# A change to a kernel

A Trainium2 kernel in raw Bass. Each change is traced through the code before it is run; then its result is given, and at the end why.

## The inputs

From the reference program:

~~~python
kernel_name = 'mk_macaron_d2_jaxref_r8_1c71b8'
~~~

The reference program's inputs, by name, type and shape:

~~~text
L0_attn_x: float32 [4, 512, 128]
L0_attn_wq: float32 [128, 128]
L0_attn_bq: float32 [128]
L0_attn_wk: float32 [128, 128]
L0_attn_bk: float32 [128]
L0_attn_wv: float32 [128, 128]
L0_attn_bv: float32 [128]
L0_attn_wo: float32 [128, 128]
L0_attn_bo: float32 [128]
L0_attn_rot_cos: float32 [512, 4]
L0_attn_rot_sin: float32 [512, 4]
L0_ffn_k0: bool [256, 512]
L0_ffn_k1: bool [512, 512]
L0_ffn_k2: bool [512, 128]
L0_ffn_s0: float32 []
L0_ffn_s1: float32 []
L0_ffn_s2: float32 []
L1_attn_W_write: float32 [128, 128]
L1_attn_W_read: float32 [128, 128]
L1_attn_W_beta: float32 [8, 128]
L1_attn_decay: float32 [8]
L1_ffn_Wqkv: float32 [6, 128, 3072]
L1_ffn_q_scale: float32 [6, 64]
L1_ffn_k_scale: float32 [6, 64]
L1_ffn_Wo: float32 [6, 1024, 128]
L1_ffn_ln_g: float32 [6, 128]
L1_ffn_ln_b: float32 [6, 128]
L1_ffn_W1: float32 [6, 128, 682]
L1_ffn_b1: float32 [6, 682]
L1_ffn_W2: float32 [6, 341, 128]
L1_ffn_b2: float32 [6, 128]
~~~

## The kernel

This version passes the check below. Parts that the changes do not touch are left out, as marked.

~~~python
from contextlib import ExitStack
import numpy as np
import concourse.bass as bass
from concourse import mybir
P = 128
F32 = mybir.dt.float32
BF16 = mybir.dt.bfloat16
U8 = mybir.dt.uint8
I32 = mybir.dt.int32
ALU = mybir.AluOpType
ACT = mybir.ActivationFunctionType
AXX = mybir.AxisListType.X
BATCH, SEQ, DIM = 4, 512, 128
# ... lines 14 to 17 left out
DEPTH, HEADS, DH, WIN = 6, 16, 64, 32
INNER = HEADS * DH
PAIRS = HEADS // 2
HALF = DH // 2
WINS = P // WIN
KEYS = 2 * WIN
HALO = WIN
# ... lines 25 to 36 left out
NORMS = 2 * HEADS + TILES
# ... lines 38 to 51 left out
class Step:
    def __init__(self, run, i, k):
        self.k, self.run, self.i = k, run, i
        self.T, self.A, self.B, self.C, self.D = [self.tile(age) for age in range(5)]
        self.chain, self.chain_before = self.chain_at(k), self.chain_at(k - 1)
        self.y, self.cen, self.bc, self.gate, self.up, self.down = [self.rows(at) for at in range(7, 13)]
    def tile(self, age):
        return Tile(self.run, self.i, self.k - age) if 0 <= self.k - age < TOTAL else None
    def rows(self, at):
# ... lines 61 to 86 left out
    for k in range(HEAD_STEPS):
        step(Step(run, 0, k))
    with eng.Fori(0, 2) as i:
        for k in range(HEAD_STEPS, HEAD_STEPS + PERIOD):
            step(Step(run, i, k))
    for k in range(HEAD_STEPS + 2 * PERIOD, ALL_STEPS):
        step(Step(run, 0, k))
def spread(ap, axis, shape):
    return ap.unsqueeze(axis).broadcast_to(shape)
class Semaphores:
    def __init__(self, nc, ctx, stage):
        self.nc, self.ctx, self.stage, self.held = nc, ctx, stage, {}
    def __call__(self, name):
        if name not in self.held:
            self.held[name] = self.ctx.enter_context(self.nc.semaphore(f"{self.stage}_{name}"))
# ... lines 102 to 108 stand in the diff
    final_chain = Step(run, 0, TOTAL + 4).chain
    ctx = ExitStack()
    with ctx:
        def sb(name, shape, dt=F32):
            return ctx.enter_context(nc.sbuf_tensor(f"{tag}_{name}", shape, dt))
        def ps(name, shape):
            return ctx.enter_context(nc.psum_tensor(f"{tag}_{name}", shape, F32))
        w_qk = sb("w_qk", [P, 2, 2 * INNER])
        w_vT = sb("w_vT", [P, PAIRS, DIM])
        w_o = sb("w_o", [P, PAIRS, DIM])
        w_vo = sb("w_vo", [P, 2, 2, PAIRS, DIM])
        w_1 = sb("w_1", [P, 2, 2 * FFB, P])
        w_2 = sb("w_2", [P, 2, FFB, DIM])
        vec = sb("vec", [P, 2, VEC])
        b_h = sb("b_h", [P, 2, 2 * FFB])
        qk_scale = sb("qk_scale", [P, 2, DEPTH, DH])
        rot = sb("rot", [P, 2, 2, TILES, DH])
        rot_l = sb("rot_l", [P, 2, 2, 2, TILES, DH])
# ... lines 127 to 135 left out
        qT = sb("qT", [P, PAIRS, P])
        kT = sb("kT", [P, PAIRS, HALO + SEQ])
        x_tok = sb("x_tok", [P, TILES, 2, DIM])
        probs = sb("probs", [P, HEADS, KEYS])
        neg_max = sb("neg_max", [P, HEADS])
        row_sum = sb("row_sum", [P, HEADS])
        row_inv = sb("row_inv", [P, HEADS])
        pT = sb("pT", [P, 2, HEADS, WIN])
        px = sb("px", [P, 2, WINS, HEADS, WIN])
# ... lines 145 to 167 left out
        ps_t, ps_s = ps_w[:, 0:2, :], ps_w[:, 2:4, :]
        ps_y = ps("ps_y", [P, 512])
        ps_f = ps("ps_f", [P, 512])
        ps_heads = ps_s[:, :, :].rearrange("p a (h k) -> p (a h) k", k=KEYS)
# ... lines 172 to 227 left out
        def _(pe):
            def project(T, which, done):
                for c in range(2):
                    cols = slice(which * INNER + c * 512, which * INNER + (c + 1) * 512)
                    last = nc.tensor.matmul(ps_qk[:, c, :], Z[:, T.col:T.col + P], w_qk[:, T.parity, cols],
                                            start=True, stop=True)
                last.then_inc(done, 1)
            def turn(B, which, done):
                for p in range(PAIRS):
                    last = nc.tensor.transpose(ps_t[:, p // 4, (p % 4) * P:(p % 4 + 1) * P],
                                               qk[:, B.odd, which, p * P:(p + 1) * P], ident[:])
                last.then_inc(done, 1)
            def tokens(B):
                for half in range(2):
                    at = B.col - WIN * (1 - half)
# ... lines 243 to 252 stand in the diff
                        for h in range(2):
                            rows = slice(DH * h, DH * h + DH)
                            last = nc.tensor.matmul(
                                ps_heads[w * WIN:(w + 1) * WIN, h * PAIRS + p, :],
                                qT[rows, p, w * WIN:(w + 1) * WIN], kT[rows, p, col:col + KEYS],
                                start=False, stop=True, skip_group_check=True)
                last.then_inc(pe_s, 1)
            def gather(C):
                for half in range(2):
                    for w in range(WINS):
                        rows = slice(w * WIN, (w + 1) * WIN)
                        last = nc.tensor.matmul(ps_w[:, w, :], x_tok[rows, C.t, half, :],
                                                pT[rows, half].rearrange("p h q -> p (h q)"),
                                                start=half == 0, stop=half == 1)
                last.then_inc(pe_px, 1)
            def output(D, pairs):
                for p in pairs:
                    for h in range(2):
                        last = nc.tensor.matmul(
                            ps_y[:, D.t * P:(D.t + 1) * P].rearrange("p (w q) -> p w q", q=WIN),
                            w_vo[:, D.parity, h, p, :], px[:, D.odd, :, 2 * p + h, :],
                            start=p == 0 and h == 0, stop=p == PAIRS - 1 and h == 1, skip_group_check=True)
                return last
            def merge(layer, parity, quarter):
# ... lines 277 to 280 left out
                rows = slice(DH * (quarter % 2), DH * (quarter % 2) + DH)
                for j in range(4):
                    p = quarter // 2 * 4 + j
                    last = nc.tensor.matmul(ps_f[:, j * P:(j + 1) * P], w_vT[rows, p, :], w_o[rows, p, :],
                                            start=True, stop=True, skip_group_check=True)
# ... lines 286 to 309 left out
            def place_1(s):
# ... lines 311 to 315 left out
                if s.bias():
                    layer, parity = s.bias()
                    pe.wait_ge(w2_in[parity], (layer - parity) * 24 + 48)
                    for i in range(2 * FFB):
                        last = nc.tensor.matmul(ps_f[:, i:i + 1], w_1[:, parity, i, :], vec[:, parity, 1:2],
                                                start=True, stop=True, skip_group_check=True)
                    last.then_inc(pe_bias, 1)
                if s.cen:
# ... lines 324 to 328 left out
                    nc.tensor.matmul(ps_f[:], centre[:], Z[:, s.cen.col:s.cen.col + SEQ], start=True,
# ... lines 330 to 336 left out
            def place_2(s):
# ... lines 338 to 342 left out
                if s.cen:
                    pe.wait_ge(act_cen, s.cen.m + 1)
                    for t in range(TILES):
                        last = nc.tensor.matmul(ps_f[:, t:t + 1], xn_sq[:, t * P:(t + 1) * P], mean_col[:],
                                                start=True, stop=True, skip_group_check=True)
# ... lines 348 to 365 left out
            def broadcast(s):
# ... lines 367 to 371 left out
                for t in range(TILES):
                    last = nc.tensor.transpose(ps_f[:, t * P:(t + 1) * P], rstd[:, t:t + 1].broadcast_to([P, P]), ident[:])
# ... lines 374 to 382 left out
            def step(s):
# ... lines 384 to 426 left out
                if D:
                    output(D, range(last_pairs, PAIRS)).then_inc(pe_y, 1)
# ... lines 429 to 434 left out
            def finish(f, prev):
                pe.wait_ge(dve_y, f.m + 1)
                nc.tensor.matmul(ps_w[:, 0, :], centre[:], Z[:, f.col:f.col + SEQ], start=True, stop=True).then_inc(pe_cen, 1)
                pe.wait_ge(act_cen, f.m + 1)
                for t in range(TILES):
                    last = nc.tensor.matmul(ps_w[:, 1, t:t + 1], xn_sq[:, t * P:(t + 1) * P], mean_col[:],
                                            start=True, stop=True, skip_group_check=True)
# ... lines 442 to 447 left out
                for t in range(TILES):
                    last = nc.tensor.transpose(ps_w[:, 2, t * P:(t + 1) * P], rstd[:, t:t + 1].broadcast_to([P, P]), ident[:])
# ... lines 450 to 465 left out
        def _(act):
# ... lines 467 to 471 left out
            def gathered(C, half):
                pair = slice(2 - 2 * half, 4 - 2 * half)
# ... lines 474 to 567 left out
        def _(dve):
            lower, upper = slice(0, 64), slice(64, P)
# ... lines 570 to 579 left out
            def rotate(T, which):
# ... lines 581 to 583 left out
                cos = spread(rot_l[:, T.parity, which, 0, T.t, :], 1, [P, HEADS, DH])
                nc.vector.tensor_tensor(turned[:, which, 0, :].rearrange("p (h d) -> p h d", d=DH),
                                        flat(ps_qk[:]).rearrange("p (h d) -> p h d", d=DH), cos, ALU.mult)
                swapped = flat(ps_qk[:]).rearrange("p (h two d) -> p h two d", two=2, d=HALF)[:, :, ::-1, :]
                sin = spread(rot_l[:, T.parity, which, 1, T.t, :].rearrange("p (two d) -> p two d", two=2),
                             1, [P, HEADS, 2, HALF])
                nc.vector.tensor_tensor(turned[:, which, 1, :].rearrange("p (h two d) -> p h two d", two=2, d=HALF),
                                        swapped, sin, ALU.mult).then_inc(dve_turn, 1)
            def sum_squares(T, which):
                nc.vector.reduce_sum(sumsq[:, which * HEADS:(which + 1) * HEADS, 0], squares[:, which, :]
                                     .rearrange("p (h d) -> p h d", d=DH), AXX).then_inc(dve_ss, 1)
            def residual(f, D):
                dve.wait_ge(pe_y, D.n + 1)
                for half, at in ((lower, f.col), (upper, f.col + 1)):
                    rows = Z[half, at:at + SEQ]
                    last = nc.vector.tensor_tensor(rows, ps_y[half, :], rows, ALU.add)
                last.then_inc(dve_y, 1)
            def feed(f):
                dve.wait_ge(pe_down, f.m + 1)
                for half, at in ((lower, f.col), (upper, f.col + 1)):
                    rows = Z[half, at:at + SEQ]
                    last = nc.vector.scalar_tensor_tensor(rows, ps_f[half, :], vec[half, f.parity, VEC - 1:VEC], rows,
# ... lines 606 to 624 left out
            def step(s):
                T, A, B, C, D = s.T, s.A, s.B, s.C, s.D
                if C:
                    dve.wait_ge(act_exp, C.n + 1)
                    nc.vector.reduce_sum(row_sum[:], probs[:], AXX).then_inc(dve_sum, 1)
# ... lines 630 to 660 left out
                if s.cen:
                    f = s.cen
                    dve.wait_ge(pe_var, f.m + 1)
                    nc.vector.tensor_scalar(sumsq[:, 2 * HEADS:NORMS, 0], ps_f[:, 0:TILES], EPS, 0.5,
# ... lines 665 to 667 left out
                if s.chain is not None:
# ... lines 669 to 674 left out
                    nc.vector.tensor_reduce(floor[:], sumsq[:], AXX, ALU.max).then_inc(dve_floor, 1)
                if B:
                    dve.wait_ge(pe_s, B.n + 1)
                    nc.vector.tensor_reduce(neg_max[:], ps_heads, AXX, ALU.max, negate=True).then_inc(dve_max, 1)
                if B:
# ... lines 680 to 683 left out
                    nc.vector.tensor_tensor(probs[:].rearrange("p (c h) k -> p h c k", h=2), by_half(ps_heads),
                                            by_half(spread(neg_max[:], 2, [P, HEADS, KEYS])),
# ... lines 686 to 694 left out
            def finish(f, prev):
                dve.wait_ge(pe_var, f.m + 1)
                nc.vector.tensor_scalar(sumsq[:, 2 * HEADS:NORMS, 0], ps_w[:, 1, 0:TILES], EPS, 0.5,
# ... lines 698 to 700 left out
                nc.vector.tensor_reduce(floor[:], sumsq[:], AXX, ALU.max).then_inc(dve_floor, 1)
# ... lines 702 to 718 left out
        def _(pool):
            def fold_scale(layer, parity):
                for which in range(2):
                    scale = qk_scale[:, which, bass.ds(layer, 1), :].rearrange("p a d -> p (a d)")
                    nc.gpsimd.tensor_tensor(rot_l[:, parity, which, 0, :, :], rot[:, which, 0, :, :],
                                            spread(scale, 1, [P, TILES, DH]), ALU.mult)
                    for d in range(2):
                        here = slice(d * HALF, (d + 1) * HALF)
                        there = slice((1 - d) * HALF, (2 - d) * HALF)
                        last = nc.gpsimd.tensor_tensor(rot_l[:, parity, which, 1, :, here], rot[:, which, 1, :, here],
                                                       spread(scale[:, there], 1, [P, TILES, HALF]), ALU.mult)
# ... lines 730 to 736 left out
            def invert_roots(chain, bc):
                pool.wait_ge(act_guess, chain + 1)
                y = bits[:].bitcast(F32)
                for k in range(NEWTONS):
# ... lines 741 to 749 left out
                    if bc and k == NEWTONS - 1:
                        rows = slice(2 * HEADS, NORMS)
                        nc.gpsimd.tensor_tensor(rstd[:], newton[:, rows], y[:, rows], ALU.mult).then_inc(pool_rstd, 1)
# ... lines 753 to 757 left out
            def normalise(A, which):
                pool.wait_ge(pool_add, A.n * 2 + which + 1)
                heads = qk[:, A.odd, which, :].rearrange("p (h d) -> p h d", d=DH)
                inv = inv_norm[:, which * HEADS:(which + 1) * HEADS]
                nc.gpsimd.tensor_tensor(heads, heads, spread(inv, 2, [P, HEADS, DH]), ALU.mult).then_inc(pool_qk, 1)
            def step(s):
# ... lines 764 to 766 left out
                if C:
                    pool.wait_ge(dve_inv, C.n + 1)
                    nc.gpsimd.tensor_tensor(probs[:], probs[:], spread(row_inv[:], 2, [P, HEADS, KEYS]),
# ... lines 770 to 786 left out
def rotary_tables():
    half = np.arange(0, DH, 2, dtype=np.float32)
    inv_freq = (1.0 / np.power(np.float32(10000.0), half / DH)).astype(np.float32)
    t = np.arange(SEQ, dtype=np.float32)
    freqs = (t[:, None] * inv_freq[None, :]).astype(np.float32).astype(np.float64)
    base = ((half + 0.4 * DH) / (1.4 * DH)).astype(np.float64)
    scale = base[None, :] ** ((t[:, None] - SEQ // 2) / (WIN // 2)).astype(np.float64)
    both = lambda a, b: np.concatenate([a, b], -1)
    cos, sin = np.cos(freqs), np.sin(freqs)
    rows = []
    for s in (16.0 * scale, 1.0 / scale):
        rows.append([both(cos * s, cos * s), both(-sin * s, sin * s)])
    rows = np.array(rows).astype(np.float32)
    rows = rows.reshape(2, 2, TILES, P, DH).transpose(3, 0, 1, 2, 4)
    return np.ascontiguousarray(rows.reshape(P, -1))
def window_mask():
    row = np.arange(P)
# ... lines 804 to 833 left out
def layer_norm(nc, run, sem, src, dst, consts, shifted=False, fetch=()):
    tag, base = f"n{run}", run * BATCH
    ident, centre, mean_col, eps = consts["ident"], consts["centre"], consts["mean_col"], consts["eps"]
    with ExitStack() as ctx:
        def sb(name, shape):
            return ctx.enter_context(nc.sbuf_tensor(f"{tag}_{name}", shape, F32))
# ... lines 840 to 852 left out
        def _(pe):
            def centred(b):
                nc.tensor.matmul(ps[:, b, :], centre[:], src[:, cols[b]], start=True, stop=True).then_inc(pe_cen, 1)
# ... lines 856 to 876 left out
        def _(act):
# ... lines 878 to 880 left out
            def root(b):
                act.wait_ge(pe_var, base + b + 1)
                nc.scalar.activation(std[:, b, :], ps_v[:, b, 0:TILES], ACT.Sqrt, bias=eps[:, 0:1]).then_inc(act_std, 1)
# ... lines 884 to 920 left out
def sign_ffn(nc, run, sem, XT, xn, signs, prepare=None):
    tag = f"f{run}"
    w0, w1, w2, s_use = [signs[n] for n in ("w0", "w1", "w2", "s_use")]
    with ExitStack() as ctx:
        def sb(name, shape, dt=F32):
            return ctx.enter_context(nc.sbuf_tensor(f"{tag}_{name}", shape, dt))
        h0, h1 = sb("h0", [P, 2, BLK, SEQ]), sb("h1", [P, 2, BLK, SEQ])
        ps = ctx.enter_context(nc.psum_tensor(f"{tag}_ps", [P, 8, SEQ], F32))
        diff, ready, ready_1 = sem("diff"), sem("ready"), sem("ready_1")
# ... lines 930 to 932 left out
        def _(pe):
# ... lines 934 to 940 left out
            pe.wait_ge(ready, 3)
# ... lines 942 to 963 left out
        def _(act):
# ... lines 965 to 969 left out
            act.wait_ge(ready, 3)
# ... lines 971 to 980 left out
        def _(dve):
            if run == 0:
# ... lines 983 to 985 left out
                nc.vector.tensor_scalar(s_use[:, 0:2], s_in[:, 0:2], 2.0, None, ALU.mult).then_inc(ready, 1)
                nc.vector.tensor_scalar(s_use[:, 2:3], s_in[:, 2:3], 0.5, None, ALU.mult).then_inc(ready, 1)
                dve.wait_ge(diff, 1)
                nc.vector.tensor_scalar(w0[:], w0[:], 2.0, None, ALU.mult).then_inc(ready, 1)
# ... lines 990 to 993 left out
            dve.wait_ge(ready, 3)
# ... lines 995 to 1002 left out
    return dict(k0=sb("f_k0", [P, 2, FF0], U8), k1=sb("f_k1", [P, BLK, FF0], U8), k2=sb("f_k2", [P, BLK, DIM], U8),
                s=sb("f_s", [P, 3]), w0=sb("f_w0", [P, FF0]), w1=sb("f_w1", [P, BLK, FF0]), w2=sb("f_w2", [P, BLK, DIM]),
                s_use=sb("f_s_use", [P, 3]))
# ... lines 1006 to 1022 left out
    return dict(w_in=sb("m_w_in", [P, 2, DIM]), cs=sb("m_cs", [P, 2, D0 // 2]), b_in=sb("m_b_in", [P, 2, 2 * GROUPS]),
                turn=sb("m_turn", [P, 4]), w_v=sb("m_w_v", [P, DIM]), b_v=sb("m_b_v", [P, 1]), w_o=sb("m_w_o", [P, DIM]),
                b_o=sb("m_b_o", [P, 1]), w_r=sb("m_w_r", [P, 2, GROUPS, 32]), b_r=sb("m_b_r", [P, 2, GROUPS]),
                prod=sb("m_prod", [P, 4, 2 * GROUPS, D0 // 2]), shifted=sb("m_shifted", [P, 2 * GROUPS]))
def mixed_prepare(nc, sem, mixed):
    w_in, cs, w_r, b_r, prod, turn = [mixed[n] for n in ("w_in", "cs", "w_r", "b_r", "prod", "turn")]
    products, rotated, biased, ready = [sem(n) for n in ("products", "rotated", "biased", "prepared")]
    def on_vector(dve):
# ... lines 1031 to 1048 left out
        nc.vector.tensor_scalar(w_r[:, 0, :, :], w_r[:, 0, :, :], root, None, ALU.mult).then_inc(ready, 1)
        dve.wait_ge(biased, 1)
        nc.vector.tensor_scalar(b_r[:, 0, :], b_r[:, 0, :], root, None, ALU.mult).then_inc(ready, 1)
        nc.vector.tensor_scalar(b_r[:, 1, :], b_r[:, 1, :], turn[:, 3:4], None, ALU.add).then_inc(ready, 1)
        dve.wait_ge(ready, 3)
    return on_vector
def mixed_attention(nc, tag, XT, xn, consts, mixed):
    ident = consts["ident"]
    w_v, b_v, w_o, b_o, w_r, b_r = [mixed[n] for n in ("w_v", "b_v", "w_o", "b_o", "w_r", "b_r")]
    with ExitStack() as ctx:
        def sb(name, shape, dt=F32):
            return ctx.enter_context(nc.sbuf_tensor(f"{tag}_{name}", shape, dt))
# ... lines 1061 to 1086 left out
        def _(pe):
# ... lines 1088 to 1102 left out
            def scores(s, n, which):
# ... lines 1104 to 1106 left out
                rows = pair_rows(i)[which]
# ... lines 1108 to 1113 left out
            for s in range(MIX_STEPS):
# ... lines 1115 to 1135 left out
                if 0 <= m < UNITS * KB:
# ... lines 1137 to 1142 left out
                    for r in range(QUADS):
                        k = 2 * m + (1 if r < 2 else 0)
                        last = nc.tensor.matmul(ps[32 * r:32 * r + D0 + 1, O_BANK, queries],
                                                V[:, u // J0, QUADS * (u % J0) + r, a, :], pT[:, k % 6, r % 2, queries],
                                                start=a == 0 and half == 0, stop=a == KB - 1,
                                                skip_group_check=True)
# ... lines 1149 to 1194 left out
        def _(dve):
# ... lines 1196 to 1206 left out
            for s in range(MIX_STEPS):
                if s < PAIR_STEPS:
                    u, i = divmod(s, QPAIRS)
                    for r in (2 * (i % 2), 2 * (i % 2) + 1):
                        dve.wait_ge(pe_ring, n + 1)
                        nc.vector.tensor_reduce(neg_max[:, u % 2, i // 2, 32 * r + D0:32 * r + D0 + 1], ps[:, n % RING, :],
                                                AXX, ALU.max, negate=True).then_inc(dve_ring, 1)
# ... lines 1214 to 1251 left out
def mixed_weights(i):
    A = lambda n: np.asarray(i[f"L0_attn_{n}"])
    rows = lambda v: np.broadcast_to(v.reshape(1, -1), (P, v.size))
# ... lines 1255 to 1257 left out
    both = lambda at: np.concatenate([part(A("bq"), at), part(A("bk"), at)], 1)
    of = lambda t: np.where(head[:, 0] > 0, t[d // 2 % (D0 // 2)], np.float32(0))
# ... lines 1260 to 1274 left out
CH, HD = 64, 8
# ... lines 1276 to 1292 left out
    at = USES.index(name)
# ... lines 1294 to 1298 left out
def place(product, quarter):
# ... lines 1300 to 1331 left out
def delta_memory(nc, tag, XT, xn, consts, weights):
    ident = consts["ident"]
    d_w, d_tab, fetched = weights
    with ExitStack() as ctx:
        def sb(name, shape, dt=F32):
            return ctx.enter_context(nc.sbuf_tensor(f"{tag}_{name}", shape, dt))
        def sem(name):
            return ctx.enter_context(nc.semaphore(f"{tag}_{name}"))
        tab, at = {}, 0
# ... lines 1341 to 1350 left out
        at = HD * CH + 2 * CH
# ... lines 1352 to 1357 left out
        sums, rinv = sb("sums", [P, NT * HD]), sb("rinv", [P, NT * HD])
# ... lines 1359 to 1371 left out
        X = sb("X", [P, TILES, HD, SUB])
        XTs = sb("XTs", [P, 2, SEQ])
        U = sb("U", [P, TILES, HD * DD + DD])
        S = sb("S", [P, 2, 2, HQ, SUB])
# ... lines 1376 to 1393 left out
        def _(pe):
# ... lines 1395 to 1408 left out
            def turn_reads(b):
# ... lines 1410 to 1417 left out
                for q in range(2):
                    for t in range(TILES):
                        last = nc.tensor.transpose(ps[:, 4 + q, t * P:(t + 1) * P],
                                                   rk_pad[:, b * TILES + t, q * HQ:(q + 1) * HQ, :].rearrange("p h d -> p (h d)"),
                                                   ident[:])
                last.then_inc(pe_rk, 1)
            def turn_writes(b):
                pe.wait_ge(act_rk, b + 1)
                pe.wait_ge(cleared, 4)
                for t in range(TILES):
                    for q in range(2):
                        last = nc.tensor.transpose(ps[:, 6 + t // 2, (t % 2) * 256 + q * P:(t % 2) * 256 + (q + 1) * P],
                                                   rkT[:, q, b, t * P:(t + 1) * P], ident[:])
                last.then_inc(pe_wk, 1)
            def values(b):
                for t in range(TILES):
                    n = b * TILES + t
                    last = nc.tensor.matmul(ps[:, 4, t * P:(t + 1) * P], xn[:, n * P:(n + 1) * P], w_v,
                                            start=True, stop=True, skip_group_check=True)
# ... lines 1437 to 1441 left out
            def gram_turned(b, t, q):
                for hr in range(HQ):
                    for c in range(2):
                        at = t * P + c * CH
                        last = nc.tensor.matmul(ps[CH * c:CH * c + CH, 4 + hr, (q * TILES + t) * CH:(q * TILES + t + 1) * CH],
                                                keys(b, q, hr, at, CH), keys_beta(b, q, hr, at, CH),
                                                start=True, stop=True, skip_group_check=True)
                return last
            def gram_blocks(b, t, q):
                for hr in range(HQ):
                    for a in range(4):
                        at, col = t * P + a * SUB, (q * TILES + t) * SUB
                        last = nc.tensor.matmul(ps[group(a), 4 + hr, col:col + SUB],
                                                keys_beta(b, q, hr, at, SUB), keys(b, q, hr, at, SUB),
                                                start=True, stop=True, skip_group_check=True)
                return last
            def gram_reads(b, t, q):
                for hr in range(HQ):
                    for c in range(2):
                        at = t * P + c * CH
                        last = nc.tensor.matmul(ps[CH * c:CH * c + CH, 4 + hr, (q * TILES + t) * CH:(q * TILES + t + 1) * CH],
                                                keys(b, q, hr, at, CH), rkT[group(hr), q, b, 1 + at:1 + at + CH],
                                                start=True, stop=True, skip_group_check=True)
                return last
            def first_half(b, t, q):
                for hr in range(HQ):
                    h = q * HQ + hr
                    for c in range(2):
                        g = group(2 * c)
                        last = nc.tensor.matmul(bank(b, "X1", t // 2)[g, (t % 2 * HD + h) * SUB:(t % 2 * HD + h + 1) * SUB],
                                                TT[g, b % 2, hr, q, t, :], R[g, b * TILES + t, h, :],
                                                start=True, stop=True, skip_group_check=True)
                return last
            def coupling(b, t, q):
                for hr in range(HQ):
                    h = q * HQ + hr
                    for c in range(2):
                        src, dst = group(2 * c), group(2 * c + 1)
                        last = nc.tensor.matmul(bank(b, "Y2", t // 2)[dst, (t % 2 * HD + h) * SUB:(t % 2 * HD + h + 1) * SUB],
                                                N_T[src, b % 2, hr, q, t, SUB:2 * SUB], X[src, t, h, :],
                                                start=True, stop=True, skip_group_check=True)
                return last
            def second_half(b, t, q):
                for hr in range(HQ):
                    h = q * HQ + hr
                    for c in range(2):
                        g = group(2 * c + 1)
                        last = nc.tensor.matmul(bank(b, "X2", t // 2)[g, (t % 2 * HD + h) * SUB:(t % 2 * HD + h + 1) * SUB],
                                                TT[g, b % 2, hr, q, t, :], Y[g, t, h, :],
                                                start=True, stop=True, skip_group_check=True)
# ... lines 1492 to 1537 left out
            def turn_solution(b):
# ... lines 1539 to 1541 left out
                for q in range(2):
                    for t in range(TILES):
                        last = nc.tensor.transpose(bank(b + 1, "XT", q)[:, t * P:(t + 1) * P],
                                                   X[:, t, q * HQ:(q + 1) * HQ, :].rearrange("p h d -> p (h d)"), ident[:])
                last.then_inc(pe_ring, 1)
            def state_step(b, n):
                t, rows = n // 2, slice(CH * (n % 2), CH * (n % 2) + CH)
# ... lines 1549 to 1556 left out
                for q in range(2):
                    nc.tensor.matmul(ps[rows, 4, q * 64:(q + 1) * 64], XTs[:, q, n * CH:(n + 1) * CH], S[:, n % 2, q, :, 0:DD],
                                     start=True, stop=True, skip_group_check=True)
                for q in range(2):
                    for hr in range(HQ):
                        g = group(hr)
                        last = nc.tensor.matmul(ps[g, 6, q * CH:(q + 1) * CH], S[g, n % 2, q, hr, :],
                                                wkbT[g, q, b, n * CH:(n + 1) * CH], start=True, stop=True,
                                                skip_group_check=True)
                last.then_inc(pe_s1, 1)
            def value_step(b, n):
                t, rows = n // 2, slice(CH * (n % 2), CH * (n % 2) + CH)
                pe.wait_ge(act_u, CHUNKS * b + n + 1)
                if n < CHUNKS - 1:
                    for q in range(2):
                        for hr in range(HQ):
                            nc.tensor.matmul(ps[group(hr), 5, q * 64:(q + 1) * 64], wk_dw[rows, b * TILES + t, q * HQ + hr, :],
                                             U[rows, t, q * 64:(q + 1) * 64], start=True, stop=True, skip_group_check=True)
                for q in range(2):
                    for hr in range(HQ):
                        h = q * HQ + hr
                        last = nc.tensor.matmul(ps[group(hr), 7, q * CH:(q + 1) * CH], U[rows, t, h * DD:h * DD + SUB],
                                                attnT[rows, b % 2, hr, q, t, :], start=True, stop=True, skip_group_check=True)
# ... lines 1580 to 1585 left out
            def between(b, product, quarter):
                at = place(product, quarter)
# ... lines 1588 to 1607 left out
            def couple_blocks(b, l, quarter):
                g, q = divmod(quarter, 2)
                for t in range(TILES):
                    col = (quarter * TILES + t) * SUB
                    for r in range(2):
                        for c in range(2):
                            rows, out = slice(CH * c, CH * c + CH), CH * (c ^ r)
                            last = nc.tensor.matmul(bank(b, f"W{l}", r)[out:out + CH, col:col + SUB],
                                                    M_T[rows, l % 2, 2 * g + r, q, t, :], T[rows, 2 * g + r, q, t, :],
                                                    start=True, stop=True, skip_group_check=True)
                return last
            def next_inverses(b, l, quarter):
                g, q = divmod(quarter, 2)
                for t in range(TILES):
                    col = (quarter * TILES + t) * SUB
                    for r in range(2):
                        for a in range(4):
                            y = group(traded(r, a))
                            last = nc.tensor.matmul(bank(b, f"T{l}", r)[group(a), col:col + SUB],
                                                    TT[y, b % 2, 2 * g + r, q, t, :], V[y, r, g, q, t, :],
                                                    start=True, stop=True, skip_group_check=True)
# ... lines 1629 to 1665 left out
        def _(act):
# ... lines 1667 to 1686 left out
            def take_values(b, n):
                rows = slice(CH * (n % 2), CH * (n % 2) + CH)
                act.wait_ge(pe_s1, CHUNKS * b + n + 1)
                act.wait_ge(cleared, 4)
                nc.scalar.activation(U[rows, n // 2, 0:HD * DD], ps[rows, 4, 0:HD * DD], ACT.Copy).then_inc(act_u, 1)
# ... lines 1692 to 1695 left out
            def between(b, product, quarter):
                at = place(product, quarter)
# ... lines 1698 to 1735 left out
        def _(dve):
            for b in range(BATCH):
                dve.wait_ge(act_sq, b + 1)
                nc.vector.reduce_sum(sums[:, b * 32:(b + 1) * 32],
                                     sq[:, b * SEQ:(b + 1) * SEQ].rearrange("p (g d) -> p g d", d=DD), AXX).then_inc(dve_sum, 1)
# ... lines 1741 to 1746 left out
            for b in range(BATCH):
                nc.vector.tensor_tensor(rk_pad[:, b * TILES:(b + 1) * TILES].rearrange("p t h d -> p (t h) d")[:, :, 0:DD],
                                        ps[:, b, :].rearrange("p (g d) -> p g d", d=DD),
                                        spread(rinv[:, b * 32:(b + 1) * 32], 2, [P, 32, DD]), ALU.mult).then_inc(dve_rk, 1)
            dve.wait_ge(act_rate, 2)
            hr_rate, h_rate, p_rate = rates[:, 0:HD], rates[:, HD:2 * HD], rates[:, 2 * HD:]
            nc.vector.tensor_tensor(decays, spread(tab["dist"], 1, [P, HD, CH]), spread(hr_rate, 2, [P, HD, CH]),
                                    ALU.mult).then_inc(dve_arg, 1)
            nc.vector.tensor_tensor(decT, spread(tab["pos_row"], 1, [P, 2, CH]), spread(p_rate, 2, [P, 2, CH]),
                                    ALU.mult).then_inc(dve_arg, 1)
            nc.vector.tensor_tensor(dec, spread(tab["pos"], 2, [P, 2, HD]), spread(h_rate, 1, [P, 2, HD]),
# ... lines 1758 to 1762 left out
            nc.vector.scalar_tensor_tensor(nbdec[:], beta[:], -1.0, spread(dec[:, 0, :], 1, [P, NT, HD]),
                                           ALU.mult, ALU.mult).then_inc(dve_tab, 1)
            nc.vector.tensor_tensor(LT[:], decays, spread(tab["neg_strict"], 1, [P, HD, CH]), ALU.mult).then_inc(dve_tab, 1)
            ones = spread(e_one, 2, [P, HD, SUB])
            nc.vector.tensor_tensor(LA0[:].rearrange("p h q j -> p (h q) j"), spread(tab["lev0"], 1, [P, HD, SUB]), ones,
                                    ALU.mult).then_inc(dve_tab, 1)
            nc.vector.tensor_tensor(LW[:], decays, spread(tab["incl"], 1, [P, HD, CH]), ALU.mult).then_inc(dve_tab, 1)
# ... lines 1770 to 1772 left out
            def take_writes(b):
                tiles = slice(b * TILES, (b + 1) * TILES)
                dve.wait_ge(pe_wk, b + 1)
                wk = ps[:, 6:8, :].rearrange("p a (t h d) -> p (a t) h d", h=HD, d=SUB)
                nc.vector.tensor_tensor(wk_dw[:, tiles].rearrange("p t h d -> p t (h d)"),
                                        ps[:, 6:8, :].rearrange("p a (t x) -> p (a t) x", t=2),
                                        spread(decW[:], 1, [P, TILES, HD * SUB]), ALU.mult).then_inc(dve_wk, 1)
                nc.vector.tensor_tensor(R[:, tiles].rearrange("p t h d -> p (t h) d")[:, :, 0:DD],
                                        ps[:, 6:8, :].rearrange("p a (g d) -> p (a g) d", d=SUB)[:, :, 0:DD],
                                        spread(nbdec[:, tiles].rearrange("p t h -> p (t h)"), 2, [P, TILES * HD, DD]),
                                        ALU.mult).then_inc(dve_wk, 1)
            def take_v(b):
                tiles = slice(b * TILES, (b + 1) * TILES)
                dve.wait_ge(pe_v, b + 1)
                nc.vector.tensor_tensor(R[:, tiles].rearrange("p t h d -> p (t h) d")[:, :, DD:2 * DD],
                                        ps[:, 4, :].rearrange("p (g d) -> p g d", d=DD),
                                        spread(beta[:, tiles].rearrange("p t h -> p (t h)"), 2, [P, TILES * HD, DD]),
                                        ALU.mult).then_inc(dve_r, 1)
            def take_gram_turned(b):
                dve.wait_ge(pe_g, 3 * b + 1)
                nc.vector.tensor_tensor(N_T[:, b % 2].rearrange("p h q t j -> p (h q) t j"),
                                        ps[:, 4:8, :].rearrange("p h (q t j) -> p (h q) t j", q=2, t=TILES),
                                        spread(LT[:], 2, [P, HD, TILES, CH]), ALU.mult).then_inc(dve_n, 1)
            def take_gram_blocks(b):
                dve.wait_ge(pe_g, 3 * b + 2)
                for q in range(2):
                    nc.vector.tensor_tensor(T[:, :, q], ps[:, 4:8, q * P:(q + 1) * P].rearrange("p h (t j) -> p h t j", t=TILES),
                                            spread(LA0[:, :, q, :], 2, [P, HQ, TILES, SUB]), ALU.mult).then_inc(dve_t0, 1)
            def take_gram_reads(b):
                dve.wait_ge(pe_g, 3 * b + 3)
                nc.vector.tensor_tensor(attnT[:, b % 2].rearrange("p h q t j -> p (h q) t j"),
                                        ps[:, 4:8, :].rearrange("p h (q t j) -> p (h q) t j", q=2, t=TILES),
                                        spread(LW[:], 2, [P, HD, TILES, CH]), ALU.mult).then_inc(dve_at, 1)
            def first_state(b):
                nc.vector.tensor_copy(S[:, 0, :, :, 0:DD],
                                      spread(tab["one_block"].rearrange("p (h d) -> p h d", d=DD), 1, [P, 2, HQ, DD])).then_inc(dve_s, 1)
            def next_state(b, n):
                dve.wait_ge(pe_s2, CHUNKS * b + n + 1)
                if n < CHUNKS - 1:
                    nc.vector.tensor_tensor(kv[:], ps[:, 5, 0:2 * 64].rearrange("p (q x) -> p q x", q=2),
                                            spread(tab["blocks"], 1, [P, 2, HQ * DD]), ALU.mult).then_inc(dve_kv, 1)
# ... lines 1814 to 1823 left out
            def add_output(b):
                dve.wait_ge(pe_y, b + 1)
                dve.wait_ge(pool_xn, b + 1)
                cols = slice(b * SEQ, (b + 1) * SEQ)
                nc.vector.tensor_tensor(XT[:, cols], XT[:, cols], ps[:, 4, :], ALU.add).then_inc(dve_y, 1)
            def between(b, product, quarter):
                at = place(product, quarter)
# ... lines 1831 to 1845 left out
            def turn_inverses(b):
# ... lines 1847 to 1849 left out
                low, high = slice(0, CH), slice(CH, P)
                nc.vector.transpose(out[high, 1], T_r[low, 1])
                nc.vector.transpose(out[low, 1], T_r[high, 1]).then_inc(dve_tt, 1)
            def levels(b):
# ... lines 1854 to 1859 left out
                for l in range(NL):
                    for k in range(4):
                        if k == 3:
                            dve.wait_ge(pe_ring, ring_use(b, f"W{l}") + 1)
                            nc.vector.tensor_tensor(V[:].rearrange("p r g q t j -> p (r g q t) j"),
                                                    pair(b, f"W{l}").rearrange("p (m j) -> p m j", j=SUB),
                                                    spread(tab["ident32"], 1, [P, 2 * 2 * 2 * TILES, SUB]),
# ... lines 1867 to 1879 left out
            nc.vector.tensor_copy(decW[:].rearrange("p (h d) -> p h d", d=SUB), spread(dec[:, 1, :], 2, [P, HD, SUB])
# ... lines 1881 to 1914 left out
        def _(pool):
# ... lines 1916 to 1924 left out
            def mask_level(b, l):
# ... lines 1926 to 1931 left out
                nc.gpsimd.tensor_tensor(M_T[:, l % 2].rearrange("p h q t j -> p (h q t) j"),
                                        N_T[:, b % 2].rearrange("p h q t j -> p (h q t) j"),
                                        spread(tab["levT"][:, l * CH:(l + 1) * CH], 1, [P, HQ * 2 * TILES, CH]),
                                        ALU.mult).then_inc(pool_m, 1)
            def unit_diagonal(b):
                pool.wait_ge(dve_t0, 2 * b + 2)
                M = T[:].rearrange("p h q t j -> p (h q t) j")
                nc.gpsimd.tensor_tensor(M, M, spread(tab["ident32"], 1, [P, HQ * 2 * TILES, SUB]), ALU.add).then_inc(pool_t, 1)
            def decay_reads(b):
                pool.wait_ge(pe_g, 3 * b + 2)
                pool.wait_ge(act_rate, 3)
                for q in range(2):
                    last = nc.gpsimd.tensor_tensor(wkbT[:, q, b, :].rearrange("p (c i) -> p c i", i=CH),
                                                   rkT[:, q, b, 1:SEQ + 1].rearrange("p (c i) -> p c i", i=CH),
                                                   spread(decT[:, q, :], 1, [P, CHUNKS, CH]), ALU.mult)
                last.then_inc(pool_rd, 1)
            scale_writes(0)
            for b in range(BATCH):
# ... lines 1950 to 1954 left out
                mask_level(b, 2)
                if b == 0:
                    scale_writes(2)
                mask_level(b, 3)
                if b == 0:
                    scale_writes(3)
                    for k in range(BATCH):
                        cols = slice(k * SEQ, (k + 1) * SEQ)
                        nc.gpsimd.tensor_tensor(XT[:, cols], XT[:, cols], xn[:, cols], ALU.add).then_inc(pool_xn, 1)
                decay_reads(b)
def build(nc, dram, out):
    with ExitStack() as ctx:
        def sb(name, shape, dt=F32):
            return ctx.enter_context(nc.sbuf_tensor(name, shape, dt))
        XT, ZT = sb("XT", [P, TOKENS]), sb("ZT", [P, TOKENS + 2 * P])
# ... lines 1970 to 1975 stand in the diff
        norm_sems, sign_sems, window_sems, mixed_sems = [
            Semaphores(nc, ctx, s) for s in ("norm", "sign", "window", "mixed")]
        front = ExitStack()
        front_sb = lambda name, shape, dt=F32: front.enter_context(nc.sbuf_tensor(name, shape, dt))
        signs, mixed = sign_tensors(front_sb), mixed_tensors(front_sb)
        signs["loaded"], mixed["loaded"] = sign_sems("loaded"), mixed_sems("loaded")
        with nc.Block() as block:
            @block.sync
            def _(sp):
                sp.dma_start(XT[:], dram["x"]).then_inc(loaded, 16)
                sp.dma_start(ident[:], dram["ident"]).then_inc(loaded, 16)
                sp.dma_start(mask_in[:].rearrange("p a k -> p (a k)"), dram["mask"]).then_inc(loaded, 16)
                for name in ("k0", "k1", "k2"):
                    sp.dma_start(signs[name][:].rearrange("p a b -> p (a b)"), dram[name]).then_inc(signs["loaded"], 16)
                sp.dma_start(signs["s"][:], dram["s"]).then_inc(signs["loaded"], 16)
                for name in ("w_in", "cs", "b_in"):
                    sp.dma_start(mixed[name][:].rearrange("p a b -> p (a b)"), dram[name]).then_inc(mixed["loaded"], 16)
                for name, given in (("turn", "turn"), ("w_v", "w_v"), ("b_v", "b_v"), ("w_o", "a_w_o"), ("b_o", "b_o")):
                    sp.dma_start(mixed[name][:], dram[given]).then_inc(mixed["loaded"], 16)
            @block.vector
            def _(dve):
                nc.vector.memset(eps[:], EPS).then_inc(ready, 1)
                nc.vector.memset(one[:], 1.0).then_inc(ready, 1)
                nc.vector.memset(ZT[:, TOKENS:], 0.0).then_inc(ready, 1)
                dve.wait_ge(loaded, 3 * 16)
                nc.vector.tensor_copy(ident_b[:], ident[:]).then_inc(ready, 1)
# ... lines 2002 to 2009 stand in the diff
        layer_norm(nc, 1, norm_sems, XT, ZT, consts)
        mixed_attention(nc, "a0", XT, ZT, consts, mixed)
        layer_norm(nc, 2, norm_sems, XT, ZT, consts)
        sign_ffn(nc, 1, sign_sems, XT, ZT, signs)
        front.close()
        layer_norm(nc, 3, norm_sems, XT, ZT, consts, shifted=True)
        windowed_layers(nc, 0, window_sems, ZT, consts, dram, XT, added)
        d_w, d_tab = [sb(n, [P, dram[n].shape[1]]) for n in ("d_w", "d_tab")]
        layer_norm(nc, 4, norm_sems, XT, ZT, consts, fetch=((d_w, dram["d_w"], fetched), (d_tab, dram["d_tab"], fetched)))
        delta_memory(nc, "a1", XT, ZT, consts, (d_w, d_tab, fetched))
        layer_norm(nc, 5, norm_sems, XT, ZT, consts, shifted=True)
        windowed_layers(nc, 1, window_sems, ZT, consts, dram, XT, added, (out, stored))
def kernel(**inputs):
    import concourse.bacc as bacc
    from concourse.bass_utils import run_bass_kernel_spmd as run
    arrays = {"x": np.ascontiguousarray(np.asarray(inputs["L0_attn_x"]).reshape(TOKENS, DIM).T),
              "ident": np.eye(P, dtype=np.float32), "mask": window_mask(), "rot": rotary_tables()}
# ... lines 2027 to 2032 left out
    dram["kept_w_vo"] = nc.dram_tensor("kept_w_vo", (DEPTH, P, 2 * PAIRS * DIM), F32, kind="Internal").ap()
# ... lines 2034 to 2036 left out
~~~

## The check

Each version is built for the chip and then run in the instruction-level simulator with its race detector on. The run must end, and the outputs must be finite and agree with the reference within bounds. A version can fail by a data race, a semaphore race, a deadlock, NaN or inf, wrong values, a read of memory that it has not written, or a refusal by the build. The simulator fills memory that was never written with NaN and refuses most reads of bytes that still belong to an earlier tile.

## Change 1, to the kernel above

~~~diff
--- before.py
+++ after.py
@@ -102,7 +102,7 @@
         return self.held[name]
 def windowed_layers(nc, run, sem, Z, consts, dram, XT, added, store=None):
     tag = f"w{run}"
-    ident, ident_b, mask = consts["ident"], consts["ident_b"], consts["mask"]
+    ident, ident_b, each_b, mask = consts["ident"], consts["ident_b"], consts["each_b"], consts["mask"]
     centre, mean_col = consts["centre"], consts["mean_col"]
     N0, M0, L0 = run * TOTAL, run * DEPTH * BATCH, run * DEPTH
     final, before_final = Rows(run, 0, DEPTH * BATCH - 1), Rows(run, 0, DEPTH * BATCH - 2)
@@ -243,10 +243,16 @@
                     last = nc.tensor.transpose(ps_f[:, half * P:(half + 1) * P], Z[:, at:at + P], ident[:])
                 last.then_inc(pe_xt, 1)
             def scores(B):
-                for a in range(2):
-                    nc.tensor.matmul(ps_s[:, a, :], ident_b[:],
-                                     spread(mask[:, min(B.t, 1), :], 1, [P, HEADS // 2, KEYS]),
-                                     start=True, stop=False, skip_group_check=True)
+                if B.t:
+                    for r in range(WINS):
+                        rows, some = slice(WIN * r, WIN * r + WIN), HEADS // WINS
+                        nc.tensor.matmul(ps_heads[:, (r % 2) * PAIRS + (r // 2) * some:(r % 2) * PAIRS + (r // 2 + 1) * some, :],
+                                         each_b[rows, :], spread(mask[rows, 1, :], 1, [WIN, some, KEYS]),
+                                         start=True, stop=False, skip_group_check=True)
+                else:
+                    for a in range(2):
+                        nc.tensor.matmul(ps_s[:, a, :], ident_b[:], spread(mask[:, 0, :], 1, [P, HEADS // 2, KEYS]),
+                                         start=True, stop=False, skip_group_check=True)
                 for p in range(PAIRS):
                     for w in range(WINS):
                         col = B.t * P + w * WIN
@@ -1970,6 +1976,7 @@
         ident, ident_b = sb("ident", [P, P]), sb("ident_b", [P, P], BF16)
         centre, mean_col = sb("centre", [P, P]), sb("mean_col", [P, 1])
         mask_in, mask = sb("mask_in", [P, 2, KEYS]), sb("mask", [P, 2, KEYS], BF16)
+        place, each_b = sb("place", [P, WIN]), sb("each_b", [P, P], BF16)
         eps, one = sb("eps", [P, 1]), sb("one", [P, 1])
         loaded, ready, stored, added, fetched = [
             ctx.enter_context(nc.semaphore(n)) for n in ("loaded", "ready", "stored", "added", "fetched")]
@@ -2002,8 +2009,12 @@
                 nc.vector.tensor_copy(mask[:], mask_in[:]).then_inc(ready, 1)
                 nc.vector.tensor_scalar(centre[:], ident[:], 1.0 / DIM, None, ALU.subtract).then_inc(ready, 1)
                 nc.vector.memset(mean_col[:], 1.0 / DIM).then_inc(ready, 1)
-                dve.wait_ge(ready, 7)
-        consts = dict(ident=ident, ident_b=ident_b, mask=mask, eps=eps, one=one, centre=centre,
+                nc.vector.reduce_sum(place[:], ident[:].rearrange("p (w i) -> p i w", i=WIN), AXX).then_inc(ready, 1)
+                dve.wait_ge(ready, 8)
+                nc.vector.tensor_copy(each_b[:].rearrange("p (w i) -> p w i", i=WIN), spread(place[:], 1, [P, WINS, WIN])
+                                      ).then_inc(ready, 1)
+                dve.wait_ge(ready, 9)
+        consts = dict(ident=ident, ident_b=ident_b, each_b=each_b, mask=mask, eps=eps, one=one, centre=centre,
                       mean_col=mean_col)
         layer_norm(nc, 0, norm_sems, XT, ZT, consts)
         sign_ffn(nc, 0, sign_sems, XT, ZT, signs, mixed_prepare(nc, mixed_sems, mixed))
~~~

### Trace

1. The diff, hunk by hunk.
- Hunk 1 adds `each_b` to the constants unpacked in `windowed_layers`.
- Hunk 2 rewrites the mask part of `scores(B)`. For `B.t == 0` it keeps two full-height matmuls into `ps_s[:, a, :]`. For `B.t > 0` it issues four matmuls, each contracting 32 rows, into four-head slices of `ps_heads`, all with `start=True`.
- Hunk 3 allocates `place` (F32, 32 columns) and `each_b` (BF16, 128 columns) in SBUF.
- Hunk 4 adds a `reduce_sum` into `place`, a wait at 8, a `tensor_copy` into `each_b` and a wait at 9, and puts `each_b` in `consts`.

2. Hunks 1, 3 and 4: are the new bytes written before they are read?
- `ready` counts `eps`, `one`, the `ZT` memset, `ident_b`, `mask`, `centre` and `mean_col`, which makes 7. The `reduce_sum` makes 8.
- `dve.wait_ge(ready, 8)` can only be met when all eight have completed, so `place` is whole before the copy reads it. The Trainium skill's Vector engine page warns that a same-engine read after write needs a semaphore, and this wait is one.
- `ident` is covered by `dve.wait_ge(loaded, 3 * 16)`: the three DMAs counted there add 48 in all, and 48 is reached only when all have landed.
- The copy brings `ready` to 9 and `dve.wait_ge(ready, 9)` holds the block's end. `each_b` therefore exists before the later windowed stage.

3. What does `each_b` hold?
- `ident[:].rearrange("p (w i) -> p i w", i=WIN)` reduced over `w` gives `place[p, i] = 1` where `p % 32 == i`, else 0. Its shape is [128, 32].
- The copy repeats it four times, so `each_b[p, 32w + i] = place[p, i]`. Both sides of the copy are [128, 4, 32].
- With rows 32r to 32r+31 as stationary operand, output partition m receives `mask[32r + m % 32, 1, :]`. That equals the old mask row if mask 1 repeats every 32 rows. The body of `window_mask` is left out, so this is not settled here.

4. Other legality points.
- The local name `place` in `build` hides the module function `place` only inside `build`. The uses in `delta_memory` resolve to the module function.
- Both operands of each new matmul start at partition 32r, one of 0, 32, 64, 96, and both are BF16. The output is F32 in PSUM, 4 × 64 = 256 columns, within one bank.
- SBUF growth is 128 + 256 bytes per partition, which is small.

5. Hunk 2: which bank does each r reach? `ps_heads` is `ps_s` seen as 16 heads of 64 columns, so heads 0–7 fill one 2 KiB bank (call it S0) and heads 8–15 the next (S1). `some` is 16 // 4 = 4.
- r = 0: heads 0–3, bank S0, SBUF rows 0–31.
- r = 1: heads 8–11, bank S1, rows 32–63.
- r = 2: heads 4–7, bank S0, rows 64–95.
- r = 3: heads 12–15, bank S1, rows 96–127.

Every head is covered exactly once, and no slice crosses a bank.

6. Does the second `start=True` in a bank disturb the first? The Trainium skill's PSUM page says a matmul with the first flag clears the written bits, not the data, of the whole 2 KiB bank across every quadrant its output touches. Each of these outputs spans all 128 partitions, so all four quadrants are cleared. For B.t = 1:
- r = 0 clears S0, writes heads 0–3 and sets their bits.
- r = 1 does the same in S1 for heads 8–11.
- r = 2 clears all of S0, including the bits of heads 0–3, then writes and sets heads 4–7. The mask data of heads 0–3 stays in memory with its bits clear.
- r = 3 does the same in S1: heads 8–11 lose their bits, heads 12–15 have theirs.

The removed code issued one `start=True` per bank, so every bit was set when the scores came.

7. What do the score matmuls then do? They carry `start=False` and write `ps_heads[w * WIN:(w + 1) * WIN, h * PAIRS + p, :]`.
- p = 0, h = 0, w = 0: head 0, bits clear, so the product overwrites the mask.
- p = 0, h = 1: head 8, bits clear, overwritten too.
- p = 3: heads 3 and 11, overwritten.
- p = 4: heads 4 and 12, bits set, so the product is added to the mask as intended.
- p = 7: heads 7 and 15, added.

Can one window's score change the result for another? The bits are per quadrant and column, and each window owns one quadrant, so each head and window is written once. Heads 0–3 and 8–11 therefore end as unmasked scores.

8. Could the bits be kept per output slice instead, so that r = 2 leaves heads 0–3 alone? `mixed_attention` gives a hint from the printed code: `start=a == 0 and half == 0` withholds the flag at `half` 1 in the same `O_BANK`, which is the form needed when one flag clears the whole bank. How `queries` depends on `half` is left out, so this is support rather than proof. The skill page's rule stands by itself.

9. What reaches the output? `neg_max`, the softmax and `probs` for heads 0–3 and 8–11 are computed from scores without the mask. No printed line applies `mask` anywhere else; some of the softmax lines are left out. Keys the mask was meant to exclude then receive ordinary weight in half the heads of three tiles out of four, in six layers of each of two runs. The values read are real scores and real `kT` columns, so they stay finite.

10. Is there also a conflict on the tensor engine? r = 0 and r = 2 are different row tiles with the same bank and the same quadrants. The PSUM page says different row tiles may not write one bank at the same time and that software must order them. Only r = 1 stands between them, and no wait does. The neighbouring matmuls are arranged otherwise: `gather` gives each row tile its own bank `ps_w[:, w, :]`, and the scores send h = 0 to S0 and h = 1 to S1. This is a second hazard, dependent on overlap in time; whether the race detector models two matmuls of one engine is not shown.

11. Waits: no wait on `pe_s` or its increment changes, since `last` still comes from the score loop and `then_inc(pe_s, 1)` is kept. No deadlock arises.

12. Weighing. The cleared bits are certain on every schedule, at every `B.t > 0`, and leave eight heads unmasked with finite numbers. The row-tile overlap in one bank is possible but depends on timing and on the detector, so it ranks second. The forecast is finite outputs that disagree with the reference.

Verdict before the run: it gives wrong values (chance of passing: 8 in 100).

### Result

The version failed with a data race.

~~~text
PsumBankConflict: PSUM bank conflict (core 0): PE WRITE(w0_ps_w) and the earlier PE WRITE(w0_ps_w) both use PSUM bank 4, partitions 0-31, and nothing orders them: the earlier instruction is PE instruction #1789 and engine PE is only synchronized with PE instructions through #1788. PSUM collision: two Tensor Engine matmuls from different row tiles (stationary operands at SBUF partitions 0 and 64, tiling mode 32x128) write the same PSUM bank quadrant (partitions 0-127 and 0-127) without ordering. The PE array runs different row tiles of one tiling mode concurrently; on trn2 this is NRT error 1004 (PSUM_COLLISION) at 4 or more fp32 columns per matmul and silently wrong sums at 1-2 columns.
Prior Instruction I-4349 :  PE Matmult wait:S[window_act_px]>=1 out=[dt.float32@w0_ps_w_set+1024:[[2048, 128], [1, 256]]] in=[dt.bfloat16@mask_set+64:[[128, 32], [0, 4], [1, 64]], dt.bfloat16@each_b_set:[[128, 32], [1, 128]]] start_tensor_calc=True stop_tensor_calc=False tile_size=(32, 128) tile_position=(0, 0) 
Current Instruction I-4351 :  PE Matmult out=[dt.float32@w0_ps_w_set+1280:[[2048, 128], [1, 256]]] in=[dt.bfloat16@mask_set+8256:[[128, 32], [0, 4], [1, 64]], dt.bfloat16@each_b_set+8192:[[128, 32], [1, 128]]] start_tensor_calc=True stop_tensor_calc=False tile_size=(32, 128) tile_position=(64, 0) 
~~~

## Trying a fix

Step 10 found it: I-4349 (r = 0, partition 0) and I-4351 (r = 2, partition 64) share bank 4, unordered past #1788. One row tile and one `start=True` per bank also cures step 6; partitions 0 and 64 match the scores' `h` rows.

~~~diff
--- before.py
+++ after.py
@@ -245,8 +245,8 @@
             def scores(B):
                 if B.t:
-                    for r in range(WINS):
-                        rows, some = slice(WIN * r, WIN * r + WIN), HEADS // WINS
-                        nc.tensor.matmul(ps_heads[:, (r % 2) * PAIRS + (r // 2) * some:(r % 2) * PAIRS + (r // 2 + 1) * some, :],
-                                         each_b[rows, :], spread(mask[rows, 1, :], 1, [WIN, some, KEYS]),
+                    for a in range(2):
+                        rows = slice(DH * a, DH * a + WIN)
+                        nc.tensor.matmul(ps_s[:, a, :], each_b[rows, :],
+                                         spread(mask[rows, 1, :], 1, [WIN, HEADS // 2, KEYS]),
                                          start=True, stop=False, skip_group_check=True)
                 else:
~~~

Each bank now takes one 32-row mask matmul of 8 × 64 = 512 columns, exactly one bank, so no second row tile writes it and no second flag clears its bits. The following scores start at the same partition in each bank, 0 or 64. The remaining risk is the left-out body of `window_mask`: rows 0–31 and 64–95 must hold the pattern of every window, which is likely for later tiles. A pass is expected. Chance of passing: 87 in 100.

The patched version passed the check.

The pass confirms that no two mask matmuls meet in one bank unordered and that the outputs agree within bounds; the patched version was not run on a chip. The patch cures the fault. The try's "no second row tile writes it" holds among the mask matmuls only: `gather` writes the same two banks from rows 64–95 and 96–127, and apart from the `window_act_px` wait that the failing run prints, the lines that order it before the masks are left out. The patch gives up two of the four row tiles, so `each_b` rows 32–63 and 96–127 are no longer read. That `window_mask` repeats was guessed from left-out lines; the agreement of the outputs supports it.

## Why change 1 failed

The deciding rule is in the message and on the Trainium skill's PSUM page: different row tiles of one tiling mode may not write one bank × quadrant at once, and software must order them. The removed code kept it: each mask matmul contracted all 128 rows of `ident_b` as a single tile, and no other mask matmul wrote its bank. On a chip the failing version risks error 1004, as each matmul writes 256 columns.

The trace in hindsight. Step 10 found the exact pair and saw that no wait stands between the two. Its "dependent on overlap in time" is right for a chip, but not for the check, whose race detector reports the missing order itself. Step 12 is the false step: it ranked the pair second because it "depends on timing and on the detector", and forecast wrong values. Whether the detector models two matmuls of one engine was open at step 10; the message shows that it does, and the run stopped before any outputs were compared.

Steps 6 and 7 follow from the skill page's rule on `start=True`, but no run shows their wrong values, as the run stopped first. The patched version has one `start=True` per bank, covering all eight heads, so its pass does not test those two steps either.

Step 10 also names only r = 0 and r = 2; r = 1 and r = 3 pair likewise in the other bank.

To carry over. When a matmul is split by contraction rows into several row tiles of one tiling mode, check that no two of them write the same PSUM bank and quadrant without something that orders them, such as a wait; queue order alone does not, and this race detector reports the missing order. Check also that a later `start=True` in that bank and quadrant does not clear the bits of an earlier slice that is still to be added to.
